# A change to a kernel

A Trainium2 kernel in raw Bass. Each change is traced through the code before it is run; then its result is given, and at the end why.

## The inputs

From the reference program:

~~~python
kernel_name = 'mk_gnn_preln_d4_gnn_r32_7fdc14'
~~~

The reference program's inputs, by name, type and shape:

~~~text
x: float32 [3125, 128]
src: int32 [53125]
dst: int32 [53125]
edge_type_8: int32 [53125]
edge_weight: float32 [53125]
L0_gnn_W1: float32 [128, 128]
L0_gnn_W2: float32 [128, 128]
L0_gnn_a_s: float32 [128]
L0_gnn_a_t: float32 [128]
L1_gnn_weight: float32 [4, 128, 128]
L1_gnn_w_comp: float32 [8, 4]
L1_gnn_root_weight: float32 [128, 128]
L1_gnn_bias: float32 [128]
L2_gnn_W1: float32 [128, 128]
L2_gnn_b1: float32 [128]
L2_gnn_g1: float32 [128]
L2_gnn_be1: float32 [128]
L2_gnn_W2: float32 [128, 128]
L2_gnn_b2: float32 [128]
L2_gnn_g2: float32 [128]
L2_gnn_be2: float32 [128]
L3_gnn_Wq1: float32 [128, 128]
L3_gnn_bq1: float32 [128]
L3_gnn_Wk1: float32 [128, 128]
L3_gnn_bk1: float32 [128]
L3_gnn_Wv1: float32 [128, 128]
L3_gnn_bv1: float32 [128]
L3_gnn_We1: float32 [1, 128]
L3_gnn_Ws1: float32 [128, 128]
L3_gnn_bs1: float32 [128]
L3_gnn_Wq2: float32 [128, 128]
L3_gnn_bq2: float32 [128]
L3_gnn_Wk2: float32 [128, 128]
L3_gnn_bk2: float32 [128]
L3_gnn_Wv2: float32 [128, 128]
L3_gnn_bv2: float32 [128]
L3_gnn_We2: float32 [1, 128]
L3_gnn_Ws2: float32 [128, 128]
L3_gnn_bs2: float32 [128]
~~~

## The kernel

This version passes the check below. Parts that the changes do not touch are left out, as marked.

~~~python
import concourse.bass as bass
from concourse import mybir
from contextlib import ExitStack
class Tally:
    def __init__(self, sem):
        self.sem, self.n, self.at = sem, 0, None
    def enter(self, i, per):
        self.at = (i, per, self.n)
    def leave(self, trips):
        _, per, start = self.at
        self.n, self.at = start + per * trips, None
    def leave_iteration(self):
# ... lines 13 to 19 left out
def gnn_stack_kernel(nc, A, out):
    f32, bf16, i32, u32, u8 = mybir.dt.float32, mybir.dt.bfloat16, mybir.dt.int32, mybir.dt.uint32, mybir.dt.uint8
    ALU, ACT, AX = mybir.AluOpType, mybir.ActivationFunctionType, mybir.AxisListType
    ds = bass.ds
    N, D = A["x"].shape
    E = A["src"].shape[0]
    P = 128
    TPG, GPC = 4, 8
    TPC = TPG * GPC
    NCH = -(-E // (P * TPC))
    T = NCH * TPC
    EP = T * P
    NB = 2 * -(-(N + P) // (2 * P))
    NP = NB * P
    NBK = -(-N // P)
    NV = NBK * P
    NG = NCH * GPC
    SPAN = TPG * P
    assert TPG == 4 and NG % 4 == 0
    QS = 4
    TS = 4
    RSLOTS = [24, 15, 15]
# ... lines 42 to 48 stand in the diff
    BIG = 1e30
    EPS = 1e-5
    LASTROWS = N - (N // P) * P
    FULLB = N // P
    BATCH = [(0, 2), (2, 5)] + [(b, min(b + 5, NBK)) for b in range(5, NBK, 5)]
# ... lines 54 to 58 left out
    assert NP % NCH == 0 and NCH * TPC * P - E < P and TPC * HEADS == P
    ctx = ExitStack()
    with ctx:
        ctx.enter_context(nc.allow_non_contiguous_dma(reason="columns of a few vectors, and one value for each window"))
        def sb(name, shape, dt=f32):
            return ctx.enter_context(nc.sbuf_tensor(name, shape, dt))
        def sem(name):
            return ctx.enter_context(nc.semaphore(name))
        def dram(name, shape, dt=f32):
            return nc.dram_tensor(name, shape, dt).ap()
        dpad = dram("dst_padded", (EP + 2,), i32)
        drow = dram("dst_in_window", (EP,), bf16)
        penrow_d = dram("open_tiles", (2, NCH, TPC), bf16)
        att0_d = dram("gat_rows", (NV, 132))
# ... lines 73 to 78 stand in the diff
        hT = sb("h_transposed", [P, NP])
        numS = sb("sums_transposed", [P, N + SPAN])
        extS = sb("extra_sums_transposed", [8, N + SPAN])
        numT, extT = numS[:, 0:NP], extS[:, 0:NP]
        ring = sb("gathered_rows", [P, RSLOTS[1] * TPG * 2 * D])
# ... lines 84 to 88 left out
        dstP = sb("dst_in_window_by_edge", [P, T])
        startP = sb("segment_start_by_edge", [P, T], bf16)
        ewP = sb("edge_weight_by_edge", [P, T])
        srcI = sb("src_index", [P, T], i32)
# ... lines 93 to 104 left out
        Sb = sb("edge_node_onehot", [P, SBN, TPG, P])
        prod = sb("query_key_products", [P, 2, TPG * D])
        msg = sb("messages", [P, 2, TPG, D])
        STa = sb("window_distance", [P, 2, TPG * P], bf16)
        ST = sb("node_edge_onehot", [P, 2, TPG * P])
        drow_sb = sb("dst_in_window_row", [P, 2, 2 * TPG * P], bf16)
        qwin = sb("query_window", [P, QS, TPG, 132])
# ... lines 112 to 149 left out
        small = sb("gcn_small", [P, 16])
        pads_sb = Sb[0:1, 0].rearrange("p t j -> p (t j)")[:, 0:1 + P].bitcast(i32)
        iota_pi = sb("partition_int", [P, 1], i32)
        ones_f = sb("ones", [P, P])
        headmask = sb("head_mask", [P, HEADS])
        sel_deg = M2s[0:8, :]
# ... lines 156 to 171 stand in the diff
                           for a, n in ((0, 6), (6, 2), (8, 8)))
        offsets_f = msg[0:1, 0].rearrange("p t d -> p (t d)")[:, 0:T]
        tmpA = msg[:, 1, :, :]
        tmpB = msg[:, 0, :, :]
        basisW = prod[:, 1, :].rearrange("p (b d) -> p b d", d=D)
        wqT = ST[:, 0, 0:2 * P].rearrange("p (q d) -> p q d", d=P)
        blkT = msg[:, 1, 0:2, :]
        iota_i = hrow[:, 0, :].bitcast(i32)
        dst3 = [ring[:, j * NCH * P:(j + 1) * NCH * P].rearrange("q (c p) -> q c p", p=P) for j in range(3)]
        base_col = ring[0:TPC, 3 * NCH * P:3 * NCH * P + NCH]
        penB_in = ring[0:1, 3 * NCH * P + P:3 * NCH * P + P + NCH * P // 2].bitcast(bf16).rearrange("q (c h t) -> q c h t", h=HEADS, t=TPC)
# ... lines 183 to 191 left out
        QX = [ctx.enter_context(nc.psum_tensor(f"QX{i}", [P, TPG, 256], f32)) for i in range(2)]
        NU = [ctx.enter_context(nc.psum_tensor(f"NU{i}", [P, 512], f32)) for i in range(2)]
        MID = ctx.enter_context(nc.psum_tensor("MID", [P, 512], f32))
        MTB = ctx.enter_context(nc.psum_tensor("MTB", [P, 512], f32))
        HP = [MID, MTB]
        QXf = [q[:].rearrange("p t w -> p (t w)") for q in QX]
        names = """query_pads_stored tstored0 tstored1 tstored2 tstored3 tstored4 staged_odd part_ready ext_zeroed edge_ready
# ... lines 199 to 202 left out
            k_used ex_used ex_ready rows_used
            drow_in0 drow_in1 st_ready expand_done prod_done qwe_kept
            alpha_ready xT_ready scans_ready rows_ready rowscan_ready cols_ready M_ready MT_ready am_ready
            delta_ready fac_psum ident_ready wprep_done we_ready r0_ready tab_kept rescaled gsum_done lin_used p_ready fac_ready msg_ready s_ready nu_ready nu_used factors_ready
            zeroed stats_ready sqrt_done norm_ready h_row hT_psum hT_block tab_psum staged stored0 stored1
# ... lines 208 to 214 stand in the diff
        qwin_in = [sem(f"qwin_in{g}") for g in range(QS)]
        NDL = 16 * (3 * HEADS + 3)
        NWEIGHTS = 6 + 2 * 11 + 4 + 6
        SBASE = [0, 4 * NG, 5 * NG, NG, 2 * NG, 3 * NG]
# ... lines 219 to 223 left out
        STORE, TOTAL, OF_BLOCK = [], [], []
        count = [0] * NSLOT
        for n in range(8):
            slots = min(NSLOT, 4096 // (TABW[n] * GROUPS[n][0]))
            b0, groups, of = 0, [], {}
# ... lines 229 to 239 left out
        CH = [(q, min(q + 512, NV)) for q in range(0, NV, 512)]
        NCHK = len(CH)
        def staged_rows(n, b):
            slot, b0, m, before = STORE[n][OF_BLOCK[n][b]]
            at = STAGE_AT[n] + (slot * GROUPS[n][0] + b - b0) * TABW[n]
            return stage[:, at:at + TABW[n]], slot, before
        block = ctx.enter_context(nc.Block())
        ATT = [dict(k=0, H=1, table=att0_d, width=132, win=q0_d, ww=4, v0=0),
# ... lines 248 to 253 stand in the diff
        def in_slot(s, ring_size):
            return s // ring_size + 1
        def landed(k, s):
            slot = s % RSLOTS[k]
            before = sum(-(-(NG - slot) // RSLOTS[j]) for j in range(k) if slot < RSLOTS[j])
            return 16 * TPG * (before + in_slot(s, RSLOTS[k]))
        def rows_of(a, s):
            rows = ring[:, 0:RSLOTS[a["k"]] * TPG * a["width"]].rearrange("p (t w) -> p t w", w=a["width"])
# ... lines 262 to 273 left out
        def _(sp):
# ... lines 275 to 283 left out
            for name, to in (("src", src_in.bitcast(i32)), ("edge_type_8", type_in.bitcast(i32)), ("edge_weight", ew_in)):
# ... lines 285 to 288 left out
                sp.dma_start(to[rows:rows + 1, NCH - 1, 0:E - full - rows * P],
                             A[name][full + rows * P:E].unsqueeze(0)).then_inc(S["edges_loaded"], 16)
# ... lines 291 to 298 left out
            sp.dma_start(baseI[:], dpad[1:EP + 1].rearrange("(g q) -> g q", q=P)[:, 0].unsqueeze(0)).then_inc(S["dst_loaded"], 16)
            sp.dma_start(nbI[:], dpad[0:EP].rearrange("(c q) -> c q", q=TPC * P)[:, 0].unsqueeze(0)).then_inc(S["dst_loaded"], 16)
            def store_tables(n, parts):
                for slot, b0, m, _ in STORE[n]:
                    if n == 3:
                        sp.wait_ge(S["staged"], STG[3] + (b0 + m + 1) // 2)
                        sp.wait_ge(S["staged_odd"], (b0 + m) // 2)
                    else:
                        sp.wait_ge(S["staged"], STG[n] + b0 + m)
                    at = STAGE_AT[n] + slot * GROUPS[n][0] * TABW[n]
                    rows = stage[:, at:at + m * TABW[n]].rearrange("p (b w) -> p b w", w=TABW[n])
                    for table, width, off in parts:
                        sp.dma_start(table[b0 * P:(b0 + m) * P, :].rearrange("(b p) d -> p b d", p=P),
                                     rows[:, :, off:off + width]).then_inc(S[f"tstored{slot}"], 16)
            def tables_stored(n):
                for slot in range(NSLOT):
                    sp.wait_ge(S[f"tstored{slot}"], TOTAL[n][slot])
            def attention_inputs(a):
# ... lines 317 to 329 left out
                for s in range(NG):
# ... lines 331 to 335 left out
                    for t in range(TPG):
                        sp.dma_start(qwin[:, s % QS, t, 0:a["ww"]].bitcast(u8),
                                     win[ds(bases[t], P * row)].rearrange("(p w) -> p w", w=row)).then_inc(qwin_in[s % QS], 16)
# ... lines 339 to 345 left out
            sp.wait_ge(S["stored1"], 16)
            for h in range(HEADS):
                sp.dma_start(penF_row[:, :, h, 1:TPC + 1], penrow_d[0:1]).then_inc(S["pen_loaded"], 16)
                sp.dma_start(penB_in[:, :, h, 0:TPC - 1], penrow_d[1:2, :, 0:TPC - 1]).then_inc(S["pen_loaded"], 16)
            sp.wait_ge(S["stored0"], 16)
# ... lines 351 to 359 stand in the diff
                tables_stored(QUERY[j])
                attention_inputs(ATT[1 + j])
            for b0, b1 in ((0, 6), (6, 12), (12, 18), (18, 22), (22, FULLB)):
                sp.wait_ge(S["xo_ready"], b1)
                sp.dma_start(out[b0 * P:b1 * P, :].rearrange("(b p) d -> p b d", p=P), xN[:, b0:b1, :]).then_inc(S["out_stored0"], 16)
# ... lines 365 to 368 left out
        def _(pool):
# ... lines 370 to 391 left out
            def attention_gathers(n, a):
# ... lines 393 to 395 left out
                for s in range(NG):
# ... lines 397 to 403 left out
                    for t in range(TPG):
                        pool.indirect_dma_start(
                            out=rows_of(a, s)[:, t, :], out_offset=None, in_=a["table"],
                            in_offset=bass.IndirectOffsetOnAxis(ap=srcI[:, TPG * s + t:TPG * s + t + 1].bitcast(u32), axis=0)
                        ).then_inc(gathered[s % slots], 16)
            def linear_gathers(n, p):
# ... lines 410 to 423 stand in the diff
                    m = b1 - b0
                    part = edge_part[:, b0:b1, :]
                    own.step(pool.tensor_tensor(
                        part.rearrange("p b (h d) -> p b h d", h=HEADS),
                        WeB[j][:].rearrange("p (h d) -> p h d", h=HEADS).unsqueeze(1).broadcast_to([P, m, HEADS, HD]),
                        exN2[:, b0:b1, 0:4].unsqueeze(3).broadcast_to([P, m, HEADS, HD]), ALU.mult))
                    pool.wait_ge(own.sem, own.value())
                    last = pool.tensor_tensor(part, part, brow[:, 1 + j, :].unsqueeze(1).broadcast_to([P, m, D]), ALU.add)
# ... lines 432 to 439 left out
            pool.memset(numS[:, 0:NV], 0.0).then_inc(S["zeroed"], 1)
            linear_gathers(1, LIN[0])
            pool.wait_ge(S["deg_psum"], 13)
            pool.memset(extS[:, 0:NV], 0.0).then_inc(S["ext_zeroed"], 1)
            linear_gathers(2, LIN[1])
            linear_gathers(3, LIN[2])
            pool.wait_ge(S["hT_all"], 2 * NCHK)
            pool.memset(numS[:, 0:NV], 0.0).then_inc(S["zeroed"], 1)
# ... lines 448 to 450 left out
            pool.memset(extS[:, 0:NV], 0.0).then_inc(S["ext_zeroed"], 1)
            pool.wait_ge(S["fin_psum"], 4 * NBK)
            pool.memset(numS[:, 0:NV], 0.0).then_inc(S["zeroed"], 1)
# ... lines 454 to 456 left out
        def _(act):
            own = Tally(S["act_own"])
            act.wait_ge(S["consts_ready"], 1)
            act.dma_start(dpad[0:1].unsqueeze(0), pads_sb[0:1, 0:1]).then_inc(S["pads_stored"], 16)
            act.dma_start(dpad[E + 1:EP + 2].unsqueeze(0), pads_sb[0:1, 1:EP + 2 - E]).then_inc(S["pads_stored"], 16)
# ... lines 462 to 486 left out
            act.dma_start(q0_d[NV:NP, :], fill[0:NP - NV, 0:4]).then_inc(S["query_pads_stored"], 16)
            act.dma_start(q_d[NV:NP, :], fill[0:NP - NV, 0:132]).then_inc(S["query_pads_stored"], 16)
# ... lines 489 to 491 left out
            act.copy(R0[:, D:D + 2], QXf[1][:, 3 * D:3 * D + 2]).then_inc(S["r0_ready"], 1)
            act.copy(G1T[:], QXf[1][:, D:2 * D])
            act.copy(G2T[:], QXf[1][:, 2 * D:3 * D])
            act.copy(wqT.rearrange("p a b -> p (a b)"), QXf[1][:, 512:768]).then_inc(S["wT_used"], 1)
# ... lines 496 to 501 left out
            act.copy(facs[:], neg_iota_p[:].broadcast_to([P, 2])).then_inc(S["wprep_done"], 1)
# ... lines 503 to 512 left out
            def turned(b, m):
                act.wait_ge(S["hT_psum"], NBK * m + b + 1)
                act.copy(hT[:, b * P:(b + 1) * P], HP[b % 2][:, 0:P]).then_inc(S["hT_block"], 1)
            def stage_table(b, n):
                to, slot, before = staged_rows(n, b)
                act.wait_ge(S["tab_psum"], NBK * n + b + 1)
                act.wait_ge(S[f"tstored{slot}"], before)
                if n == 0:
                    act.copy(to[:, 0:132], QXf[b % 2][:, 0:132]).then_inc(S["tab_kept"], 1)
                elif n == 1:
                    act.copy(to, QXf[b % 2][:, 0:NREL * D]).then_inc(S["staged"], 1)
                else:
                    act.activation(to, QXf[b % 2][:, 0:D], ACT.Copy, scale=dinvN[:, b:b + 1]).then_inc(S["staged"], 1)
# ... lines 526 to 536 left out
            def attention(a):
                k, b, cb, H = a["k"], att_base(a), a["k"] * NCH, a["H"]
                L3 = k > 0
                def targets(s):
                    half = s // 2 % 2
                    if s % 2 == 0:
                        act.wait_ge(S[f"drow_in{half}"], 16 * (k * (NG // 4) + s // 4 + 1))
# ... lines 544 to 548 left out
                def edge_terms(s):
                    act.wait_ge(S["expand_done"], b + s + 1)
                    if L3:
                        g = s % GPC
                        act.wait_ge(S["k_used"], (k - 1) * NG + s + 1)
                        act.copy(qwe[:, s // GPC % 2, :, TPG * g:TPG * (g + 1)].rearrange("p h t -> p t h"),
                                 QX[s % 2][:, :, D:D + HEADS]).then_inc(S["qwe_kept"], 1)
                def exponentials(c):
# ... lines 557 to 562 left out
                    act.activation(facs[0:ex, 1:2], MID[0:ex, 387:388], ACT.Exp).then_inc(S["fac_ready"], 1)
                def edge_onehots(s):
                    to = Sb[:, s % SBN]
# ... lines 566 to 574 left out
                    act.activation(to, to, ACT.Relu, bias=1.0, scale=-1.0).then_inc(S["s_ready"], 1)
# ... lines 576 to 589 left out
            act.wait_ge(S["deg_ready"], 1)
            act.activation(dinvN[:, 0:NBK], exN[:, 0:NBK, 2], ACT.Sqrt, bias=1.0).then_inc(S["deg_sqrt"], 1)
            norm_tables(1, 1)
            for j in range(13):
                act.wait_ge(S["deg_psum"], j + 1)
                act.activation(dinvT[:, j * 256:(j + 1) * 256], QXf[j % 2][:, 0:256], ACT.Sqrt, bias=1.0
                               ).then_inc(S["deg_sqrt"], 1)
            norm_tables(2, 2)
            def graph_norm(j):
                act.wait_ge(S["gsq_ready"], 2 * j + 1)
                act.activation(squares, numT[:, 0:N], ACT.Square, bias=small[:, 2:3], accum_out=small[:, 3:4]
                               ).then_inc(S["gsum_ready"], 1)
                act.wait_ge(S["gsum_psum"], 2 * j + 2)
                act.activation(small[:, 4:5], MTB[:, 1:2], ACT.Sqrt, bias=eps_t[:], scale=1.0 / (N * D)).then_inc(S["gsqrt_done"], 1)
                act.wait_ge(S["gsq_ready"], 2 * j + 2)
# ... lines 605 to 610 stand in the diff
            for q in range(NCHK):
                for b in range(CH[q][0] // P, CH[q][1] // P):
                    if b % 2 == 0:
# ... lines 614 to 619 stand in the diff
            norm_tables(3, 4)
            attention(ATT[1])
            for b in range(NBK):
                turned(b, 4)
            attention(ATT[2])
        @block.vector
        def _(dve):
            d = Tally(S["dve"])
            def then(ins):
                dve.wait_ge(d.sem, d.step(ins))
            def tt(o, x, y, op):
                return dve.tensor_tensor(o, x, y, op)
# ... lines 632 to 635 left out
            dve.tensor_scalar(ident[:], iota_j[:], small[:, 15:16], None, ALU.is_equal).then_inc(S["ident_ready"], 1)
# ... lines 637 to 645 left out
            for q in range(2):
                dve.tensor_scalar(hrow[:, q, :], ones_f[:], wecol[:, 2 + q:3 + q], None, ALU.mult)
                dve.tensor_scalar(WeH8[q][:, 4:8], headmask[:], wecol[:, q:q + 1], None, ALU.mult).then_inc(S["we_ready"], 1)
# ... lines 649 to 659 left out
            dve.tensor_copy(ewP[:], QXf[0][:, 0:T]).then_inc(S["idx_ready"], 1)
            dve.wait_ge(S["r0_ready"], 1)
            then(tt(R0[:, 130:131], R0[:, 128:129], R0[:, 129:130], ALU.add))
            dve.tensor_scalar(R0[:, 131:132], R0[:, 130:131], 0.2, None, ALU.mult).then_inc(S["r0_ready"], 1)
# ... lines 664 to 685 left out
            def kept_rows(b):
                to, slot, before = staged_rows(0, b)
                dve.wait_ge(S["tab_kept"], b + 1)
                dve.tensor_copy(wx[:, b, :], QXf[b % 2][:, 0:D])
                tt(to[:, 132:133], to[:, 130:131], to[:, 131:132], ALU.max).then_inc(S["staged"], 1)
            def stage_table(b, n):
                to, slot, before = staged_rows(n, b)
                dve.wait_ge(S["tab_psum"], NBK * n + b + 1)
                dve.wait_ge(S[f"tstored{slot}"], before)
                if n == 3:
                    dve.tensor_scalar(to, QXf[b % 2][:, 0:D], dinvN[:, b:b + 1], None, ALU.mult).then_inc(S["staged_odd"], 1)
                else:
                    j, at = (n - 4) // 2, (n - 4) % 2 * 2 * D
                    tt(to, QXf[(b + (n in QUERY)) % 2][:, 0:TABW[n]], bq[j][:, at:at + TABW[n]], ALU.add).then_inc(S["staged"], 1)
            def new_rows(b, f):
# ... lines 701 to 708 left out
                elif f == 1:
                    tt(tmpA[:, b % 2, :], o, brow[:, 0, :], ALU.add).then_inc(S["fin_used"], 1)
                    dve.wait_ge(S["fin_used"], NBK + b + 1)
                    then(dve.scalar_tensor_tensor(xb, tmpA[:, b % 2, :], 0.0, xb, ALU.max, ALU.add))
                else:
                    tt(xb, o, xb, ALU.add).then_inc(S["fin_used"], 1)
# ... lines 715 to 734 left out
            def attention(a):
# ... lines 736 to 738 left out
                kb = (k - 1) * NG
# ... lines 740 to 758 left out
                def add_sums(s):
# ... lines 760 to 763 left out
                    if s % GPC == 0:
                        dve.wait_ge(S["rescaled"], cb + s // GPC + 1)
                    elif not L3 or s + LAG >= NG:
                        dve.wait_ge(S["ex_used"], b + s)
                    tt(numS[:, w], numS[:, w], NU[s % 2][:], ALU.add).then_inc(S["nu_used"], 1)
                    dve.wait_ge(S["ex_ready"], b + s + 1)
                    tt(extS[0:ex, w], extS[0:ex, w], MTB[0:ex, 0:SPAN], ALU.add).then_inc(S["ex_used"], 1)
# ... lines 771 to 783 left out
                def scores(c):
                    if L3:
                        dve.wait_ge(S["qwe_kept"], kb + GPC * c + GPC)
                        then(tt(am[:], qwe[:, c % 2], ewP[:, c * TPC:(c + 1) * TPC].unsqueeze(1).broadcast_to([P, HEADS, TPC]), ALU.mult))
                        tt(alpha[:], am[:], alphax[:], ALU.add).then_inc(S["alpha_ready"], 1)
                    else:
                        dve.wait_ge(S["expand_done"], b + GPC * c + GPC)
                        for g in range(GPC):
                            dve.wait_ge(gathered[(GPC * c + g) % RSLOTS[k]], landed(k, GPC * c + g))
# ... lines 793 to 797 left out
                        tt(alphax[:, 0, :], alpha[:, 0, :], qx[:, :, 3], ALU.max).then_inc(S["alpha_ready"], 1)
# ... lines 799 to 816 left out
                def segment_maxima(c):
# ... lines 818 to 820 left out
                    tt(Ms[0:LN, :], Ms[0:LN, :], M2s[0:LN, :], ALU.max).then_inc(S["M_ready"], 1)
                def below_maxima(c):
# ... lines 823 to 835 left out
                    dve.tensor_scalar((delta_ext3 if L3 else delta_ext0)[:, 0:2 * H].rearrange("p (a h) -> p a h", h=H), dl,
                                      cont_row[:, c:c + 1], None, ALU.mult).then_inc(S["delta_ready"], 1)
# ... lines 838 to 845 left out
                def rescale(c):
                    shared, = load_values(dve, nbI[0:1, c:c + 1], f"shared_{k}_{c}", 1, N)
                    dve.wait_ge(S["fac_ready"], cb + c + 1)
                    if c:
                        dve.wait_ge(S["ex_used"], b + GPC * c)
                    w = ds(shared, 1)
                    dve.tensor_scalar(numT[:, w], numT[:, w], facs[:, 0:1], None, ALU.mult)
                    dve.tensor_scalar(extT[0:ex, w], extT[0:ex, w], facs[0:ex, 1:2], None, ALU.mult).then_inc(S["rescaled"], 1)
# ... lines 854 to 869 left out
                dve.wait_ge(S["ex_used"], b + NG)
            def linear(p):
# ... lines 872 to 876 left out
                def onehots(k):
                    K = NG * p["k"] + k
                    if k >= GPC:
                        dve.wait_ge(S["rows_used"], K - GPC + 1)
# ... lines 881 to 892 stand in the diff
                        piece = dinvT[:, c * (NP // NCH):(c + 1) * (NP // NCH)]
                        dve.reciprocal(piece, piece)
                    if k % 4 == 0:
                        held["base"] = load_values(dve, span_baseI[0:1, k:k + 4], f"lin_span_{K}", 4, N)
                    dve.wait_ge(S["rows_used"], K + 1)
                    if k:
# ... lines 899 to 904 stand in the diff
                EXT[0] += 1
                then(dve.tensor_copy(exN[:, 0:NBK, :].rearrange("p b e -> p (b e)"), MID[:, 0:8 * NBK]))
            EXT = [0]
            dve.wait_ge(S["x_loaded"], 32)
# ... lines 909 to 911 left out
            then(tt(dst_rel, i3[1][0:TPC], base_col.bitcast(i32).unsqueeze(2).broadcast_to([TPC, NCH, P]), ALU.subtract))
            dve.tensor_copy(drow_out, dst_rel)
            tt(dst3[0], i3[1], i3[0], ALU.not_equal)
            then(tt(dst3[2], i3[1], i3[2], ALU.not_equal))
            dve.tensor_scalar(nbI[:], nbI[:], 0, None, ALU.max)
            dve.tensor_scalar(cont_row[:], dst3[0][0:1, :, 0], -1.0, 1.0, ALU.mult, ALU.add).then_inc(S["lanes_ready"], 1)
# ... lines 918 to 924 left out
            dve.tensor_scalar(baseI[:], tile_f, 4.0 * ATT[0]["ww"], None, ALU.mult).then_inc(S["offsets_ready"], 1)
# ... lines 926 to 933 left out
            dve.tensor_copy(startP[:], NU[1][:, 0:T]).then_inc(S["idx_ready"], 1)
# ... lines 935 to 940 left out
            dve.memset(done_mark[:], 0.0).then_inc(S["numT_ready"], 1)
# ... lines 942 to 944 left out
            dve.tensor_scalar(baseI[:], offsets_f, float(ATT[1]["ww"] // ATT[0]["ww"]), None, ALU.mult).then_inc(S["offsets_ready"], 1)
            dve.tensor_copy(sel_deg, ident[0:8, 2:3].broadcast_to([8, P])).then_inc(S["deg_ready"], 1)
# ... lines 947 to 954 left out
            dve.memset(done_mark[:], 0.0).then_inc(S["numT_ready"], 1)
            norm_tables(1, 2, 2)
            def graph_layer(j):
                for q in range(NCHK):
                    dve.wait_ge(S["gcn_pre_psum"], NCHK * j + q + 1)
                    w = slice(*CH[q])
                    tt(numS[:, w], QXf[q % 2][:, 0:CH[q][1] - CH[q][0]], dinvT[:, w], ALU.mult).then_inc(S["gcn_pre_used"], 1)
                linear(LIN[1 + j])
                tt(numS[:, N:NV], numS[:, N:NV], dinvT[:, N:NV], ALU.mult)
                dve.scalar_tensor_tensor(numT[:, 0:N], numT[:, 0:N], 1.0, dinvT[:, 0:N], ALU.mult, ALU.mult,
                                         accum_out=small[:, 0:1]).then_inc(S["gsum_ready"], 1)
# ... lines 966 to 970 left out
                dve.scalar_tensor_tensor(small[:, 2:3], MTB[:, 0:1], -1.0 / (N * D), bc, ALU.mult, ALU.add).then_inc(S["gsq_ready"], 1)
# ... lines 972 to 985 left out
            def scaled_rows(b, j):
# ... lines 987 to 992 left out
                tt(tmpB[:, b % 4, :], QXf[b % 2][:, 512:512 + D], edge_part[:, b, :], ALU.add).then_inc(S["fin_used"], 1)
            def summed_rows(b, j):
                dve.wait_ge(S["fin_used"], (3 + j) * NBK + b + 1)
                if j == 0:
                    if b >= 2:
                        dve.wait_ge(S["hT_psum"], 4 * NBK + b - 1)
                    tt(hrow[:, b % 2, :], tmpA[:, b % 4, :], tmpB[:, b % 4, :], ALU.add).then_inc(S["h_row"], 1)
                else:
                    tt(xN[:, b, :], tmpA[:, b % 4, :], tmpB[:, b % 4, :], ALU.add).then_inc(S["xo_ready"], 1)
            for j in range(2):
                attention(ATT[1 + j])
                dve.memset(done_mark[:], 0.0).then_inc(S["numT_ready"], 1)
# ... lines 1005 to 1007 left out
                tt(exN2[:, 0:NBK, 0:4], exN[:, 0:NBK, 4:8], exN2[:, 0:NBK, 4:8], ALU.mult).then_inc(S["part_ready"], 1)
# ... lines 1009 to 1018 left out
        def _(pe):
            I = ident
            def mm(o, l, r, start=True, stop=True):
                return pe.matmul(o, l, r, start=start, stop=stop)
# ... lines 1023 to 1051 left out
            def table_block(b, m, n):
                k = (b + (n in QUERY)) % 2
                if n == 3:
                    pe.wait_ge(S["hT_all"], b * P // 512 + 1)
# ... lines 1056 to 1074 left out
            def finish_block(b, f):
                if b == 0:
                    if f < 2 or f > 2:
                        pe.wait_ge(S["numT_ready"], (1, 2, None, 3, 4)[f])
                if f == 2:
                    pe.wait_ge(S["hT_all"], NCHK + b * P // 512 + 1)
# ... lines 1081 to 1105 left out
            def attention(a):
# ... lines 1107 to 1109 left out
                kb = (k - 1) * NG
                sb0 = SBASE[k]
                def expand(s):
                    c, g = divmod(s, GPC)
                    pe.wait_ge(S["st_ready"], b + s + 1)
                    pe.wait_ge(qwin_in[s % QS], 16 * TPG * (k * (NG // QS) + in_slot(s, QS)))
                    if L3:
                        if s >= 2:
                            pe.wait_ge(S["qwe_kept"], kb + s - 1)
                    elif g == 0 and c >= 2:
                        pe.wait_ge(S["am_ready"], cb + c - 1)
                    for t in range(TPG):
                        to = QX[s % 2][:, t, 0:132] if L3 else QXf[c % 2][:, 4 * (TPG * g + t):4 * (TPG * g + t) + 4]
                        last = mm(to, onehot_of(k, s)[:, t * P:(t + 1) * P], qwin[:, s % QS, t, 0:a["ww"]])
                    last.then_inc(S["expand_done"], 1)
                def turn_scores(c):
                    pe.wait_ge(S["alpha_ready"], cb + c + 1)
                    x = (alpha if L3 else alphax)[:].rearrange("p h t -> p (h t)")
                    pe.transpose(MID[:, 0:P], x, I[:]).then_inc(S["xT_ready"], 1)
                def tile_ends(c):
                    pe.wait_ge(S["scans_ready"], cb + c + 1)
                    mm(MID[0:1, P:2 * P], Fs[:, P - 1:P], I[:])
                    mm(MID[0:1, 2 * P:3 * P], Bs[:, 0:1], I[:]).then_inc(S["rows_ready"], 1)
                def tile_starts(c):
                    pe.wait_ge(S["rowscan_ready"], cb + c + 1)
                    mm(MID[:, 384:385], before_row[:], ones_row[:, 0:1])
                    mm(MID[:, 385:386], after_row[:], ones_row[:, 0:1]).then_inc(S["cols_ready"], 1)
                def turn_maxima(c):
                    pe.wait_ge(S["M_ready"], cb + c + 1)
                    pe.transpose(MID[:, 0:P], Ms[:], I[:]).then_inc(S["MT_ready"], 1)
# ... lines 1140 to 1144 left out
                def node_sums(s):
                    c, g = divmod(s, GPC)
                    off = offsets(s, f"off_{k}")
# ... lines 1148 to 1156 left out
                    for t in range(TPG):
                        last = mm(MTB[0:ex, ds(off[t], P)], pe8[:, c % 2, 0:ex, TPG * g + t], Sb[:, s % SBN, t, :], False, t == TPG - 1)
                    last.then_inc(S["ex_ready"], 1)
                HOPS = {0: (turn_scores, tile_ends), 1: (tile_starts, turn_maxima), 2: (spread_changes,)}
                for s in range(-1, last_step):
                    if 0 <= s + 1 < NG:
                        expand(s + 1)
                    if 0 <= s - LAG < NG:
                        node_sums(s - LAG)
                    c, r = divmod(s - GPC, GPC)
# ... lines 1167 to 1172 stand in the diff
                    off = offsets(k, f"lin_off_{p['k']}")
                    if K >= 2:
# ... lines 1175 to 1185 stand in the diff
                    last = pe.transpose(MID[:, 8 * b:8 * b + 8], extT[:, b * P:(b + 1) * P], I[0:8, 0:8])
                last.then_inc(S["ext_psum"], 1)
            def self_loops(j):
                for q in range(NCHK):
                    if q > 1:
                        pe.wait_ge(S["gcn_pre_used"], NCHK * j + q - 1)
# ... lines 1192 to 1197 left out
            def graph_sums(j):
                pe.wait_ge(S["gsum_done"], j + 1)
                mm(MTB[:, 0:1], ones_f[:], small[:, 1:2]).then_inc(S["gsum_psum"], 1)
                pe.wait_ge(S["gsum_ready"], 2 * j + 2)
                mm(MTB[:, 1:2], ones_f[:], small[:, 3:4]).then_inc(S["gsum_psum"], 1)
# ... lines 1203 to 1213 left out
            for q in range(13):
                pe.wait_ge(S["deg_sqrt"], max(q, 1))
                mm(QXf[q % 2][:, 0:256], sel_deg, extT[:, 256 * q:256 * q + 256]).then_inc(S["deg_psum"], 1)
# ... lines 1217 to 1259 left out
~~~

## The check

Each version is built for the chip and then run in the instruction-level simulator with its race detector on. The run must end, and the outputs must be finite and agree with the reference within bounds. A version can fail by a data race, a semaphore race, a deadlock, NaN or inf, wrong values, a read of memory that it has not written, or a refusal by the build. The simulator fills memory that was never written with NaN and refuses most reads of bytes that still belong to an earlier tile.

## Change 1, to the kernel above

~~~diff
--- before.py
+++ after.py
@@ -42,7 +42,8 @@
     FIRST_SLOT = [16, 0, 0]
     LAG = 12
     SBN = 3
-    LRING = 9
+    LRING = 8
+    TURN, LEAD = 7, 5
     AHEAD = 4
     HEADS, HD = 4, D // 4
     NREL, NBASE = A["L1_gnn_w_comp"].shape
@@ -73,6 +74,7 @@
         rel_d = dram("relation_rows", (NV * NREL, D))
         gcn_d = dram("gcn_rows", (NV, D))
         kv_d = dram("key_value_rows", (NV, 2 * D))
+        srow_d = dram("src_place_and_block", (2, EP), bf16)
         q0_d = dram("gat_target_scores", (NP, 4))
         q_d = dram("query_rows", (NP, 132))
         xN = sb("x_rows", [P, NB, D])
@@ -156,16 +158,33 @@
         done_mark = sb("done_mark", [1, 1])
         sbrow = sb("tile_backward_row", [1, P])
         wcomp = sb("relation_coefficients", [P, NREL * NBASE])
-        at_dinv = LRING * TPG * D
+        at_dinv = (LRING + 1) * TPG * D
         at_stage = at_dinv + NP
         at_part = at_stage + 4096
         assert at_part + NV <= RSLOTS[1] * TPG * 2 * D and RSLOTS[0] * TPG * 132 <= RSLOTS[1] * TPG * 2 * D
         lrows = ring[:, 0:at_dinv].rearrange("p (t w) -> p t w", w=D)
+        picked = lrows[:, LRING * TPG:(LRING + 1) * TPG, :]
         dinvT = ring[:, at_dinv:at_stage]
         stage = ring[:, at_stage:at_part]
         Sl = stage.rearrange("p (g t j) -> p g t j", t=TPG, j=P)
         edge_part = ring[:, at_part:at_part + NV].rearrange("p (b d) -> p b d", d=D)
         squares = ring[:, at_part:at_part + N]
+        table_rows = ring[:, at_part:at_part + NV].rearrange("p (b d) -> p b d", d=D)
+        src_onehot = ring[:, at_part:at_part + NV].bitcast(bf16).rearrange("p (k b e) -> p k b e", k=2, e=P)
+        src_f = prod[:, 0, 0:T]
+        src_turned = prod[:, 1, :]
+        flat_win = qwin[:].rearrange("p s t w -> p (s t w)")
+        src_block_f = flat_win[:, 0:SPAN]
+        src_split = flat_win[:, SPAN:2 * SPAN].bitcast(bf16).rearrange("p (a n) -> p a n", a=2)
+        homes = [qwin[:].rearrange("p s t w -> p (s t w)").bitcast(bf16)[:, 0:3840].rearrange("p (b w) -> p b w", w=3 * D),
+                 Sb[:].rearrange("p s t j -> p (s t j)").bitcast(bf16)[:, 0:1920].rearrange("p (b w) -> p b w", w=3 * D),
+                 ST[:].rearrange("p k n -> p (k n)").bitcast(bf16)[:, 0:1920].rearrange("p (b w) -> p b w", w=3 * D),
+                 prod[:].rearrange("p k n -> p (k n)").bitcast(bf16)[:, 0:1920].rearrange("p (b w) -> p b w", w=3 * D)]
+        PARTED = [homes[0][:, 0:5, :], homes[0][:, 5:10, :], homes[1], homes[2], homes[3]]
+        place_block = STa
+        BLOCKS = [(0, 16, msg[:].rearrange("p a t d -> p (a t d)").bitcast(bf16)[:, 0:16 * P].rearrange("p (b e) -> p b e", e=P)),
+                  (16, NBK, Sb[:].rearrange("p s t j -> p (s t j)").bitcast(bf16)[:, 1920:1920 + 9 * P].rearrange("p (b e) -> p b e", e=P))]
+        assert NBK == 25
         W1nat, W2nat, g1nat, g2nat = (prod[:, 0, m * D:(m + 1) * D] for m in range(4))
         node_work = STa[:].rearrange("p k n -> p (k n)").bitcast(f32)
         stats, mv, exN2 = (node_work[:, NB * a:NB * (a + n)].rearrange("p (b n) -> p b n", n=n)
@@ -208,7 +227,9 @@
             gcn_pre_psum gcn_pre_used
             blk_copied fin_psum fin_used ext_psum  deg_psum deg_sqrt
             gsum_psum gsum_ready gsq_ready gsqrt_done gcn_done    out_stored0  xo_ready
-            numT_ready  hT_all deg_ready""".split()
+            numT_ready  hT_all deg_ready
+            src_turned src_split_ready src_rows_stored table_reloaded part1_ready rest_ready parts_ready
+            place_in0 place_in1 place_ready src_onehot_ready picked_psum picked_rows""".split()
         S = {n: sem(n) for n in names}
         gathered = [sem(f"gathered{g}") for g in range(max(RSLOTS))]
         lgathered = [sem(f"linear_gathered{g}") for g in range(LRING)]
@@ -248,6 +269,21 @@
                dict(k=1, H=HEADS, table=kv_d, width=2 * D, win=q_d, ww=132, v0=D),
                dict(k=2, H=HEADS, table=kv_d, width=2 * D, win=q_d, ww=132, v0=D)]
         LIN = [dict(k=0, table=rel_d, idx=relI), dict(k=1, table=gcn_d, idx=srcI), dict(k=2, table=gcn_d, idx=srcI)]
+        def by_matmul(p, k):
+            return p > 0 and k % TURN == TURN - 1
+        FETCHED = [(p, k) for p in range(3) for k in range(NG) if not by_matmul(p, k)]
+        FETCH_NO = {pk: q for q, pk in enumerate(FETCHED)}
+        PICKED = [(p, k) for p in range(3) for k in range(NG) if by_matmul(p, k)]
+        PICK_NO = {pk: q for q, pk in enumerate(PICKED)}
+        PICK_AT = {(p, k - LEAD + t): (p, k, t) for p, k in PICKED for t in range(TPG)}
+        PICKS = len(PICKED) // 2
+        def pick_no(p, k, t):
+            return TPG * PICK_NO[p, k] + t
+        def linear_rows(p, k):
+            if by_matmul(p, k):
+                return picked
+            q = FETCH_NO[p, k] % LRING
+            return lrows[:, TPG * q:TPG * q + TPG, :]
         ORDER = ["att0", "lin0", "lin1", "lin2", "att1", "att2"]
         att_base = lambda a: a["k"] * NG
         last_step = NG + LAG + 2
@@ -351,9 +387,28 @@
             tables_stored(0)
             sp.wait_ge(S["query_pads_stored"], 32)
             attention_inputs(ATT[0])
+            def picked_inputs(p, n):
+                tables_stored(n)
+                sp.dma_start(table_rows, gcn_d.rearrange("(b p) d -> p b d", p=P)).then_inc(S["table_reloaded"], 16)
+                for q, (_, k) in enumerate(PICKED[PICKS * (p - 1):PICKS * p]):
+                    done = PICKS * (p - 1) + q
+                    if done >= 2:
+                        sp.wait_ge(S["place_ready"], done - 1)
+                    sp.dma_start(drow_sb[:, done % 2, :].rearrange("p (a e) -> p a e", a=2),
+                                 srow_d[:, k * SPAN:(k + 1) * SPAN].unsqueeze(0).broadcast_to([P, 2, SPAN])
+                                 ).then_inc(S[f"place_in{done % 2}"], 16)
             store_tables(1, [(rel_d.rearrange("(n r) d -> n (r d)", r=NREL), NREL * D, 0)])
+            sp.wait_ge(S["src_split_ready"], 1)
+            for w in range(2):
+                sp.dma_start(srow_d[w, 0:3 * P * P].rearrange("(j t e) -> t j e", t=P, e=P),
+                             src_split[:, w, 0:3 * P].rearrange("p (j e) -> p j e", e=P)).then_inc(S["src_rows_stored"], 16)
+                sp.dma_start(srow_d[w, 3 * P * P:EP].rearrange("(t e) -> t e", e=P),
+                             src_split[0:T - 3 * P, w, 3 * P:4 * P]).then_inc(S["src_rows_stored"], 16)
             store_tables(2, [(gcn_d, D, 0)])
+            sp.wait_ge(S["src_rows_stored"], 16 * 4)
+            picked_inputs(1, 2)
             store_tables(3, [(gcn_d, D, 0)])
+            picked_inputs(2, 3)
             for j in range(2):
                 store_tables(KV[j], [(kv_d, 2 * D, 0)])
                 store_tables(QUERY[j], [(q_d, 132, 0)])
@@ -410,14 +465,17 @@
                 for slot in range(NSLOT):
                     pool.wait_ge(S[f"tstored{slot}"], TOTAL[n][slot])
                 for k in range(NG):
-                    K = NG * p["k"] + k
-                    if k >= LRING:
-                        pool.wait_ge(S["rows_used"], K - LRING + 1)
+                    if by_matmul(p["k"], k):
+                        continue
+                    q = FETCH_NO[p["k"], k]
+                    if q >= LRING:
+                        before, kb = FETCHED[q - LRING]
+                        pool.wait_ge(S["rows_used"], NG * before + kb + 1)
                     for t in range(TPG):
                         pool.indirect_dma_start(
-                            out=lrows[:, TPG * (K % LRING) + t, :], out_offset=None, in_=p["table"],
+                            out=linear_rows(p["k"], k)[:, t, :], out_offset=None, in_=p["table"],
                             in_offset=bass.IndirectOffsetOnAxis(ap=p["idx"][:, TPG * k + t:TPG * k + t + 1].bitcast(u32), axis=0)
-                        ).then_inc(lgathered[K % LRING], 16)
+                        ).then_inc(lgathered[q % LRING], 16)
             def edge_parts(j):
                 pool.wait_ge(S["part_ready"], j + 1)
                 for b0, b1 in ((0, 1), (1, 3), (3, 6), (6, 10), (10, 15), (15, 20), (20, NBK)):
@@ -605,6 +663,15 @@
             def graph_rows(q):
                 w = slice(*CH[q])
                 act.activation(hT[:, w], numT[:, w], ACT.Relu, bias=small[:, 7:8], scale=small[:, 6:7]).then_inc(S["hT_all"], 1)
+            def table_parts(j):
+                act.wait_ge(S["table_reloaded"], 16 * (j + 1))
+                for part in range(3):
+                    for c in range(5):
+                        if part:
+                            act.wait_ge(S["rest_ready"], 10 * j + 5 * (part - 1) + c + 1)
+                        last = act.copy(PARTED[c][:, :, part * D:(part + 1) * D], table_rows[:, 5 * c:5 * c + 5, :])
+                        last.then_inc(S["parts_ready"] if part == 2 else S["part1_ready"], 1)
+            table_parts(0)
             graph_norm(0)
             for q in range(2):
                 graph_rows(q)
@@ -614,6 +681,7 @@
                         stage_table(b, 3)
                 if q + 2 < NCHK:
                     graph_rows(q + 2)
+            table_parts(1)
             graph_norm(1)
             for q in range(NCHK):
                 graph_rows(q)
@@ -881,12 +949,74 @@
                     tt(Sl[:, k % GPC], iota_j[:].unsqueeze(1).broadcast_to([P, TPG, P]),
                        dstP[:, TPG * k:TPG * k + TPG].unsqueeze(2).broadcast_to([P, TPG, P]),
                        ALU.is_equal).then_inc(S["s_ready"], 1)
+                def source_rows():
+                    dve.tensor_copy(src_f, srcI[:]).then_inc(S["src_turned"], 1)
+                    dve.wait_ge(S["src_turned"], 2)
+                    pieces = ((slice(0, P), slice(0, 3 * P)), (slice(0, T - 3 * P), slice(3 * P, 4 * P)))
+                    for r, w in pieces:
+                        last = dve.tensor_scalar(src_block_f[r, w], MID[r, w], 1.0 / P, -(P - 1) / (2.0 * P), ALU.mult, ALU.add)
+                    then(last)
+                    for r, w in pieces:
+                        last = dve.tensor_scalar(src_block_f[r, w], src_block_f[r, w], 12582912.0, None, ALU.add)
+                    then(last)
+                    for r, w in pieces:
+                        last = dve.tensor_scalar(src_block_f[r, w], src_block_f[r, w], 12582912.0, None, ALU.subtract)
+                    then(last)
+                    for r, w in pieces:
+                        dve.scalar_tensor_tensor(src_split[r, 0, w], src_block_f[r, w], -float(P), MID[r, w], ALU.mult, ALU.add)
+                        last = dve.tensor_scalar(src_split[r, 1, w], src_block_f[r, w], 1.0, None, ALU.add)
+                    last.then_inc(S["src_split_ready"], 1)
+                def block_numbers():
+                    for b0, b1, to in BLOCKS:
+                        for b in range(b0, b1):
+                            last = dve.memset(to[:, b - b0, :], float(b + 1))
+                    then(last)
+                def table_rests():
+                    for part in range(2):
+                        for c in range(5):
+                            dve.wait_ge(S["part1_ready"], 10 * (p["k"] - 1) + 5 * part + c + 1)
+                            x = table_rows[:, 5 * c:5 * c + 5, :]
+                            tt(x, x, PARTED[c][:, :, part * D:(part + 1) * D], ALU.subtract).then_inc(S["rest_ready"], 1)
+                def places(k):
+                    q = PICK_NO[p["k"], k]
+                    dve.wait_ge(S[f"place_in{q % 2}"], 16 * (q // 2 + 1))
+                    if q >= 2:
+                        dve.wait_ge(S["src_onehot_ready"], TPG * (q - 1))
+                    dve.scalar_tensor_tensor(place_block[:, q % 2, :], drow_sb[:, q % 2, 0:SPAN], small[:, 15:16],
+                                             drow_sb[:, q % 2, SPAN:2 * SPAN], ALU.is_equal, ALU.mult).then_inc(S["place_ready"], 1)
+                def source_onehots(k, t):
+                    q, n = PICK_NO[p["k"], k], pick_no(p["k"], k, t)
+                    dve.wait_ge(S["place_ready"], q + 1)
+                    if n >= 2:
+                        dve.wait_ge(S["picked_psum"], n - 1)
+                    if t == 0 and k == TURN - 1:
+                        dve.wait_ge(S["parts_ready"], 5 * p["k"])
+                    for b0, b1, of in BLOCKS:
+                        last = tt(src_onehot[:, n % 2, b0:b1, :], of,
+                                  place_block[:, q % 2, t * P:(t + 1) * P].unsqueeze(1).broadcast_to([P, b1 - b0, P]), ALU.is_equal)
+                    last.then_inc(S["src_onehot_ready"], 1)
+                def picked_sums(k, t):
+                    n = pick_no(p["k"], k, t)
+                    dve.wait_ge(S["picked_psum"], n + 1)
+                    dve.tensor_reduce(picked[:, t, :], QXf[n % 2][:, 0:3 * D].rearrange("p (a d) -> p d a", a=3), AX.X, ALU.add
+                                      ).then_inc(S["picked_rows"], 1)
                 for k in range(AHEAD):
                     onehots(k)
+                if p["k"] == 0:
+                    source_rows()
+                else:
+                    if p["k"] == 1:
+                        block_numbers()
+                    table_rests()
                 for k in range(NG):
                     K = NG * p["k"] + k
                     if k + AHEAD < NG:
                         onehots(k + AHEAD)
+                    if (p["k"], k + 1) in PICK_AT:
+                        _, of, t = PICK_AT[p["k"], k + 1]
+                        if t == 0:
+                            places(of)
+                        source_onehots(of, t)
                     if p["k"] == 0 and k % GPC == 0:
                         c = k // GPC
                         dve.wait_ge(S["deg_sqrt"], 14)
@@ -899,6 +1029,8 @@
                         dve.wait_ge(S["lin_used"], K)
                     w = ds(held["base"][k % 4], SPAN)
                     tt(numS[:, w], numS[:, w], NU[k % 2][:], ALU.add).then_inc(S["lin_used"], 1)
+                    if (p["k"], k - 1) in PICK_AT:
+                        picked_sums(*PICK_AT[p["k"], k - 1][1:])
                 dve.wait_ge(S["lin_used"], NG * (p["k"] + 1))
             def extras():
                 dve.wait_ge(S["ext_psum"], EXT[0] + 1)
@@ -1167,6 +1299,22 @@
                     if r in HOPS and 0 <= c < NCH:
                         for hop in HOPS[r]:
                             hop(c)
+            def turn_sources():
+                pe.wait_ge(S["src_turned"], 1)
+                for j in range(3):
+                    pe.transpose(MID[:, j * P:(j + 1) * P], src_f[:, j * P:(j + 1) * P], I[:])
+                pe.transpose(MID[0:T - 3 * P, 3 * P:4 * P], src_f[:, 3 * P:T], I[:]).then_inc(S["src_turned"], 1)
+            def pick(p, k, t):
+                n = pick_no(p, k, t)
+                if n % (TPG * PICKS) == 0:
+                    pe.wait_ge(S["parts_ready"], 5 * p)
+                    pe.wait_ge(S["gcn_pre_used"], NCHK * p)
+                pe.wait_ge(S["src_onehot_ready"], n + 1)
+                if n >= 2:
+                    pe.wait_ge(S["picked_rows"], n - 1)
+                for b in range(NBK):
+                    last = mm(QXf[n % 2][:, 0:3 * D], src_onehot[:, n % 2, b, :], PARTED[b // 5][:, b % 5, :], b == 0, b == NBK - 1)
+                last.then_inc(S["picked_psum"], 1)
             def linear(p):
                 for k in range(NG):
                     K = NG * p["k"] + k
@@ -1175,11 +1323,19 @@
                         pe.wait_ge(S["lin_used"], K - 1)
                     clear(NU[k % 2], P)
                     pe.wait_ge(S["s_ready"], SBASE[3 + p["k"]] + k + 1)
-                    pe.wait_ge(lgathered[K % LRING], 16 * TPG * (K // LRING + 1))
+                    if by_matmul(p["k"], k):
+                        pe.wait_ge(S["picked_rows"], TPG * (PICK_NO[p["k"], k] + 1))
+                    else:
+                        q = FETCH_NO[p["k"], k]
+                        pe.wait_ge(lgathered[q % LRING], 16 * TPG * (q // LRING + 1))
                     for t in range(TPG):
-                        last = mm(NU[k % 2][:, ds(off[t], P)], lrows[:, TPG * (K % LRING) + t, :], Sl[:, k % GPC, t, :],
+                        last = mm(NU[k % 2][:, ds(off[t], P)], linear_rows(p["k"], k)[:, t, :], Sl[:, k % GPC, t, :],
                                   False, t == TPG - 1)
                     last.then_inc(S["rows_used"], 1)
+                    if p["k"] == 0 and k == 0:
+                        turn_sources()
+                    if (p["k"], k) in PICK_AT:
+                        pick(*PICK_AT[p["k"], k])
             def transposes_of_extras(j):
                 pe.wait_ge(S["numT_ready"], (1, 3, 4)[j])
                 for b in range(NBK):
~~~

### Trace

1. Hunks in order.
   - LRING 9→8, with TURN=7 and LEAD=5.
   - DRAM `srow_d`.
   - Ring views: `at_dinv=(LRING+1)*TPG*D`, `picked`, `table_rows`, `src_onehot`. Aliases in prod, qwin, Sb, ST, STa and msg.
   - 14 semaphores.
   - Pick tables and `linear_rows`.
   - SP: `picked_inputs` and the srow stores.
   - Pool: skips picked groups, and indexes slots by FETCH_NO.
   - ACT: `table_parts`, twice.
   - DVE: `source_rows`, `block_numbers`, `table_rests`, `places`, `source_onehots`, `picked_sums`.
   - PE: `turn_sources` (MID), `pick` (QXf), new waits in `linear`.

2. Sizes. D=128 (`QX[..., D:D+HEADS]` inside width 132, `hT` on P rows), TPC=32, NBK=25, NV=3200, NP=3328 (13 pieces of 256). `src_f` slices need 384<T≤512. Taking NCH=13: T=416, NG=104; NCH=16 would give T=512, which the slices also allow. Ring: (8+1)*512=4608 as before, so dinvT and stage do not move. at_part=12032, end 15232 ≤ 15360. `src_onehot` takes 2*25*128=6400 bf16, which is exactly 3200 words. Homes: qwin 4224 bf16 ≥3840; ST and prod 2048≥1920; Sb 3072=1920+9*128; msg 2048=16*128. All fit, and the two uses of Sb are disjoint.

3. Fetch ring. Picked groups for p>0 are k=6,13,…,97, 14 of them, so PICKS=14. Fetch q uses slot q%8, and Pool waits `rows_used` for FETCHED[q-8], the slot's last reader. PE waits `16*TPG*(q//LRING+1)`. Trip q=8 is (0,8): it waits rows_used 1, and PE waits 128 on slot 0. The next fill cannot increment before PE has used the previous one, so no wait can be met by a foreign increment. Picked rows sit in slot 8, which Pool no longer writes.

4. `source_rows` against PE. DVE copies srcI to prod, increments src_turned to 1, and waits for 2. PE reaches `turn_sources` after k=0, waits 1, and its last transpose gives 2. Could k=0 stall on DVE? Its one-hot is made in the AHEAD loop before `source_rows`, and lin_used is waited only for K>=2. No cycle. MID: its earlier reader on ACT, `exponentials`, precedes the table that group 0 gathers, and lgathered carries that order; DVE's own earlier reads precede its increment. MID[0:32, 384:512] matches a [128,32] transpose.

5. Arithmetic. For src=128b+r, src/128-127/256 lies between b-0.496 and b+0.496. Adding and subtracting 12582912 through fp32 SBUF writes rounds to b. Place ≤127 and b+1≤25 are exact in bf16. Each dependent stage is separated by `then(last)`; the earlier of each pair is before `last` in DVE's queue, which the Trainium skill calls strict FIFO. Only MID is a PSUM input per instruction. The stores write (j,t,e) order, so group k is `k*SPAN:(k+1)*SPAN`, the TPG*k+t column order of srcI.

6. Could `src_split` (qwin) be overwritten before its store has read it? ACT writes homes[0] after table_reloaded 16, which SP issues after `src_rows_stored` 16*4, the sum of all four DMAs. Closed. src_f in prod is likewise read by PE before src_split_ready, ahead of the same chain. qwin is refilled for ATT[1] by SP only after QUERY tables are stored, past linear 2.

7. Three-part split. ACT part 0 chunk c gives part1_ready 10j+c+1; DVE subtracts and gives rest_ready 10j+c+1; ACT part 1 waits that; part 2 waits 10j+5+c+1. DVE's waits `10*(p-1)+5*part+c+1` match with j=p-1. ACT waits nothing of DVE's later loop, so no cycle. Three bf16 parts hold about 24 bits.

8. `src_onehot` lies over `table_rows`. DVE first writes it at of=6, t=0, after `parts_ready` 5*p; part 2 is ACT's last reading of the rows. The table_rows reload for p=2 follows tables_stored(3), which follows graph_norm(0) and linear 1, so picks and `squares` are done. graph_norm(1) writes squares after linear 2, whose picks PE finished before `picked_rows` rose. Closed.

9. Pick pipeline, k=6: picks follow PE steps 1,2,3,4; one-hots are made in DVE loops 0,1,2,3; sums end loops 2,3,4,5. PE step 6 waits picked_rows 4, from loop 5, which needs rows_used of step 5 only. Step 3 (t=2, n=2) waits picked_rows 1, from loop 2, which needs step 2. DVE loop 2 waits picked_psum 1, from step 1. No cycle. Middle trip k=13: steps 8–11, sums from loop 9, after DVE waited rows_used for local step 9, so PE has read `picked` at step 6. Last trip k=97: steps 92–95, sums to loop 96, read at step 97.

10. `places` q: SP refills drow_sb half q%2 after place_ready q-1, so use q-2 is over; place_in is 16*(q//2+1). place_block half q%2 waits src_onehot_ready 4(q-1), exactly the four uses of q-2. For q=14 (p=2, k=6) the same counters continue: 128 on place_in0, 52 one-hots. SP blocked here only delays store_tables(3), which needs linear 1 finished anyway.

11. PSUM. A pick writes 384 fp32 in the first bank of QX[n%2]; start at b=0, stop at b=24. NU and MID are other banks. The first pick of each layer waits gcn_pre_used 7 or 14, all of self_loops' readers. DVE reduces bank n%2 while PE fills the other; pick n waits picked_rows n-1. Shapes: [128,128] bf16 by [128,384] bf16, one dtype; the reduction over a=3 gives D values.

12. Block numbers live in msg and the tail of Sb, written only at p=1 yet needed at p=2. Between the layers the printed graph_norm, graph_rows and table 3 touch neither msg nor Sb, and `table_parts(1)` touches of the two only `homes[1]`, the head of Sb; tmpA and tmpB serve f=1 and the attention layers. `then(last)` waits on all writes before their use. STa carries norm statistics, whose layer uses fall outside the two linears as printed.

13. Now every one-hot product includes all NV table rows, pads N..NV too, so a NaN pad would poison every picked row. For layer 2, `tt(numS[:, N:NV], ..., dinvT[:, N:NV])` keeps pad columns maintained and graph_rows covers NV; extS and numS are zeroed to NV. The layer-1 pads rest on x_rows' pad rows, whose initialisation is in left-out lines. `small[:, 15:16]` must also still hold the partition index; printed graph_norm code uses columns 0–7 only.

14. Weighing. No printed line produces a fault: the counters close at both ends, aliases are separated by waits, operands are legal. The riskiest access is `src_onehot` over `table_rows`, closed by `dve.wait_ge(S["parts_ready"], 5 * p["k"])`. The remaining doubt is the pad rows and unseen users of the aliased buffers. Forecast: it passes.

Verdict before the run: it passes the check (chance of passing: 80 in 100).

### Result

The version passed the check. It also gave the right result on a Trainium2 chip.

## Why change 1 passed

A near version failed with a data race:

~~~text
RaceCondition: Single-core race (core 0)
WRITE(messages) without proper synchronization with prior op READ(messages) that updates src_rows_stored to 16, but this WRITE only waited on src_rows_stored >= 0. The prior op is SDMA packets on HWDGE queue of SP (qSPDynamicHW) engines 0,1,2,3,4,5,6,7,8,9,10,11,12,13,14,15 (#541 on engine 0).
Prior Instruction I-895 :  SP DMACopy wait:S[src_split_ready]>=1 out=[dt.bfloat16@src_place_and_block_set:[[128, 128], [16384, 3], [1, 128]]] in=[dt.bfloat16@messages_set+1024:[[2048, 128], [128, 3], [1, 128]]] queue=qSPDynamicHW mode=Copy oob_is_err=True cce_op=AluOpType.bypass single_packet=False ant_dge_precooked=True  update:S[src_rows_stored]+=16
[cut]
~~~

From that version to this one:

~~~diff
--- before.py
+++ after.py
@@ -174,6 +174,7 @@
         src_f = prod[:, 0, 0:T]
         src_turned = prod[:, 1, :]
-        src_block_f = msg[:, 0].rearrange("p t d -> p (t d)")
-        src_split = msg[:, 1].rearrange("p t d -> p (t d)").bitcast(bf16).rearrange("p (a n) -> p a n", a=2)
+        flat_win = qwin[:].rearrange("p s t w -> p (s t w)")
+        src_block_f = flat_win[:, 0:SPAN]
+        src_split = flat_win[:, SPAN:2 * SPAN].bitcast(bf16).rearrange("p (a n) -> p a n", a=2)
         homes = [qwin[:].rearrange("p s t w -> p (s t w)").bitcast(bf16)[:, 0:3840].rearrange("p (b w) -> p b w", w=3 * D),
                  Sb[:].rearrange("p s t j -> p (s t j)").bitcast(bf16)[:, 0:1920].rearrange("p (b w) -> p b w", w=3 * D),
@@ -954,5 +955,8 @@
                     pieces = ((slice(0, P), slice(0, 3 * P)), (slice(0, T - 3 * P), slice(3 * P, 4 * P)))
                     for r, w in pieces:
-                        last = dve.tensor_scalar(src_block_f[r, w], MID[r, w], 1.0 / P, 12582912.0 - (P - 1) / (2.0 * P), ALU.mult, ALU.add)
+                        last = dve.tensor_scalar(src_block_f[r, w], MID[r, w], 1.0 / P, -(P - 1) / (2.0 * P), ALU.mult, ALU.add)
+                    then(last)
+                    for r, w in pieces:
+                        last = dve.tensor_scalar(src_block_f[r, w], src_block_f[r, w], 12582912.0, None, ALU.add)
                     then(last)
                     for r, w in pieces:
~~~

The easiest place to break is the reuse of the scratch that holds `src_split`. SP's four DMAs read it to fill `srow_d`, and `src_split_ready` only starts them. The rule comes from the code and the message, and the DMA page of the Trainium skill supports it: the full completion increment, and no partial count, shows that a DMA has finished with its buffer, so here the next writer, a compute instruction, is to be ordered after it.

In this version `src_split` lies in `flat_win`. Its next writer is ACT in `table_parts(0)`, through `homes[0]`. ACT waits `table_reloaded`; SP issues that reload inside `picked_inputs(1, 2)`, after `sp.wait_ge(S["src_rows_stored"], 16 * 4)`, the sum of all four DMAs. ATT[1] refills the window later still.

The near version kept `src_split` in `msg[:, 1]`. I-895 reads from `messages_set+1024`, which in bf16 elements is the start of that half. The message finds a later write of messages that had waited only for `src_rows_stored >= 0`. The writer is cut off; likely it is DVE, in `tmpA` (also `msg[:, 1]`) for the rows after linear 0, or in `block_numbers`. No printed DVE line waits on `src_rows_stored`. Moving the scratch put the next write behind SP's existing wait.

The trace in hindsight. The forecast was right. Step 6 decided it: it traced ACT's overwrite through `table_reloaded` to `src_rows_stored` 64 = 4 × 16. Step 14 ranked `src_onehot` over `table_rows` as riskiest; that access is closed too.

Two phrases, in steps 1 and 3, are false. Step 1 says 14 semaphores, but the diff adds 13 names to the list. Step 3, "slot 8, which Pool no longer writes", holds within `linear_gathers` only: for ATT[1], `rows_of` spans 15 × 4 × 256 = 15360 words of `ring`, covering slot 8 at words 4096 to 4607.

Recounted and right: 12032, 15232, 14 picks, 7 and 14, 128 and 52.

Steps 12 and 13 rested partly on left-out lines. The pass settles the pad rows and `small[:, 15:16]` for this input; the reported chip run also gave the right result.

To carry over. When a change puts a DMA's source in scratch that shares bytes with other buffers, find the next writer of those bytes under every name and trace its waits back to the DMA's full completion count.
